# A change to a kernel

A Trainium2 kernel in raw Bass. Each change is traced through the code before it is run; then its result is given, and at the end why.

## The inputs

The reference program's inputs, by name, type and shape:

~~~text
r_dense_features: float32 [2048, 128]
ids: int32 [2048, 26]
tbl_0: float32 [1250, 128]
tbl_1: float32 [1000, 128]
tbl_2: float32 [1250, 128]
tbl_3: float32 [12500, 128]
tbl_4: float32 [12500, 128]
tbl_5: float32 [12500, 128]
tbl_6: float32 [12500, 128]
tbl_7: float32 [1250, 128]
tbl_8: float32 [12500, 128]
tbl_9: float32 [12500, 128]
tbl_10: float32 [1000, 128]
tbl_11: float32 [125000, 128]
tbl_12: float32 [1250, 128]
tbl_13: float32 [1000, 128]
tbl_14: float32 [1000, 128]
tbl_15: float32 [1000, 128]
tbl_16: float32 [1250, 128]
tbl_17: float32 [12500, 128]
tbl_18: float32 [1250, 128]
tbl_19: float32 [1250, 128]
tbl_20: float32 [1250, 128]
tbl_21: float32 [12500, 128]
tbl_22: float32 [1000, 128]
tbl_23: float32 [1250, 128]
tbl_24: float32 [1250, 128]
tbl_25: float32 [1250, 128]
W_top1: float32 [607, 512]
b_top1: float32 [512]
W_top2: float32 [512, 256]
b_top2: float32 [256]
W_top3: float32 [256, 1]
~~~

## The kernel

This version passes the check below. Parts that the changes do not touch are left out, as marked.

~~~python
from contextlib import ExitStack
import numpy as np
import concourse.bass as bass
from concourse import mybir
F32 = mybir.dt.float32
F32R = mybir.dt.float32r
I32 = mybir.dt.int32
ALU = mybir.AluOpType
ACT = mybir.ActivationFunctionType
P = 128
FEATURES = 26
VECTORS = FEATURES + 1
DIM = 128
BATCH = 2048
TILES = BATCH // P
TILES_PER_UNIT = 2
UNITS = TILES // TILES_PER_UNIT
UNIT = TILES_PER_UNIT * P
ONE_HOT = [1, 10, 13, 14, 15, 22, 0]
GATHERED = [f for f in range(FEATURES) if f not in ONE_HOT]
ONE_HOT_TABLES = len(ONE_HOT)
ORDER = [0] + [f + 1 for f in GATHERED] + [f + 1 for f in ONE_HOT]
TRANSPOSED = 1 + len(GATHERED)
PER_BANK = 4
BANKFULS = TRANSPOSED // PER_BANK
SLOT = 32
SAMPLES_PER_GROUP = P // SLOT
GROUPS = P // SAMPLES_PER_GROUP
UNIT_GROUPS = TILES_PER_UNIT * GROUPS
BATCH_GROUPS = 8
BATCHES = GROUPS // BATCH_GROUPS
ROW_STEP = VECTORS + 1
PAIR_J = VECTORS - 1
PAIR_K = (VECTORS - 1) // 2
PAIRS = VECTORS * (VECTORS - 1) // 2
PAIR_CHUNKS = 3
PAIR_ROWS = PAIRS // PAIR_CHUNKS
J_PER_CHUNK = PAIR_ROWS // PAIR_K
HIDDEN1 = 512
HIDDEN2 = 256
H1_CHUNKS = HIDDEN1 // P
H2_CHUNKS = HIDDEN2 // P
ONE_HOT_RING = 12
PREFILL = 8
BEFORE_SCORES = 10
# ... lines 46 to 68 left out
def dlrm_tower(nc, dense, ids, one_hot_ids, tables, w1, w2, mlp_columns, out):
# ... lines 70 to 80 left out
    w1_pairs = w1[2 * DIM :, :].rearrange("(c r) o -> r c o", r=PAIR_ROWS)
    products = nc.dram_tensor("products_scratch", [VECTORS * VECTORS, UNIT], F32).ap()
# ... lines 83 to 86 left out
    with ctx:
        def sb(name, shape, dt=F32):
            return ctx.enter_context(nc.sbuf_tensor(name, shape, dt))
        def pb(name, shape, dt=F32):
            return ctx.enter_context(nc.psum_tensor(name, shape, dt))
        def sem(name):
            return ctx.enter_context(nc.semaphore(name))
# ... lines 94 to 97 left out
        E = sb("E", [P, 2, TILES_PER_UNIT, P * SLOT])
# ... lines 99 to 106 left out
        dense_t = sb("dense_t", [P, 2, SAMPLES_PER_GROUP, TILES_PER_UNIT, GROUPS])
        pairs_t = sb("pairs_t", [P, PAIR_CHUNKS, UNIT])
        pairs_hi = sb("pairs_hi", [P, PAIR_CHUNKS, UNIT], F32R)
        pairs_lo = sb("pairs_lo", [P, PAIR_CHUNKS, UNIT], F32R)
        w1_dense = sb("w1_dense", [P, HIDDEN1])
        w1_pair_hi = sb("w1_pair_hi", [P, PAIR_CHUNKS, HIDDEN1], F32R)
        w1_pair_lo = sb("w1_pair_lo", [P, PAIR_CHUNKS, HIDDEN1], F32R)
# ... lines 114 to 118 left out
        b1_sb = columns[:, :H1_CHUNKS]
        b2_sb = columns[:, H1_CHUNKS : H1_CHUNKS + H2_CHUNKS]
        w3_sb = columns[:, H1_CHUNKS + H2_CHUNKS :]
        h1 = sb("h1", [P, H1_CHUNKS, UNIT])
        w1_dense_parts = h1[:].rearrange("p c x -> p (c x)").rearrange("p (h o) -> p h o", h=2)
        h2 = sb("h2", [P, H2_CHUNKS, TILES_PER_UNIT, P])
        scores = sb("scores", [P, TILES_PER_UNIT, P])
# ... lines 126 to 129 left out
        acc = [pb(f"acc{b}", [P, 2 * UNIT]) for b in range(2)]
# ... lines 131 to 147 left out
        mlp_done = sem("mlp_done")
        ones_ready = sem("ones_ready")
        partial_scores_done = sem("partial_scores_done")
        scores_done = sem("scores_done")
        acc_read = sem("acc_read")
        dots_done = [sem(f"dots_done{b}") for b in range(2)]
        dots_read = [sem(f"dots_read{b}") for b in range(2)]
        prods_stored = sem("prods_stored")
        pairs_landed = sem("pairs_landed")
        last_stored = sem("last_stored")
        last_landed = sem("last_landed")
        weights_landed = sem("weights_landed")
        w1_hi_done = sem("w1_hi_done")
        w1_ready = sem("w1_ready")
        pairs_hi_done = sem("pairs_hi_done")
        pairs_ready = sem("pairs_ready")
        out_stored = sem("out_stored")
        WEIGHT_LOADS = 4
        HIDDEN = H1_CHUNKS + H2_CHUNKS
        ACC_MLP = HIDDEN + 1
        PER_UNIT = ONE_HOT_TABLES + ACC_MLP
        assert PER_UNIT % 2 == 0
        def is_unit(u, which):
            return isinstance(u, int) and u == which
        def uses_before(u):
            return (u - 1) * PER_UNIT + (ONE_HOT_TABLES + len(early))
        def lookup_use(u, k):
            if is_unit(u, 0):
                return k
            if is_unit(u, 1) and k in early:
                return ONE_HOT_TABLES + k
            if k in late:
                return uses_before(u) + (k - late.start)
            return uses_before(u - 1) + (len(late) + k + HIDDEN * (k >= 1) + (k >= 2))
        def mlp_use(u):
            if is_unit(u, UNITS - 1):
                return mlp_use(u - 1) + ACC_MLP
            return uses_before(u + 1) + (len(late) + (0 if is_unit(u, UNITS - 2) else 1))
        def any_unit(u):
            return u if isinstance(u, int) else 3
        def lookup_bank(u, k):
            return acc[lookup_use(any_unit(u), k) % 2]
        def mlp_bank(u, i):
            return acc[(mlp_use(any_unit(u)) + i) % 2]
        def scores_bank(u):
            return mlp_bank(u, HIDDEN + (0 if is_unit(u, UNITS - 2) else 1))
        READS = BATCHES * TILES_PER_UNIT // 2
        def e_out(q, j, n0, n):
            v = E[:, q, j, :].rearrange("p (g s n) -> p n s g", n=SLOT, s=SAMPLES_PER_GROUP)
            return v[:, n0 : n0 + n, :, :]
        def last_bank(j, i):
            return acc[(mlp_use(UNITS - 1) + j * ACC_MLP + i) % 2]
        def ahead(engine, count):
            if not isinstance(count, int):
                engine.compute_val(count)
            return count
        def wait(engine, semaphore, count):
            if not (isinstance(count, int) and count == 0):
                engine.wait_ge(semaphore, count)
        def all_units(engine, unit):
            unit(0, 0)
            with engine.Fori(0, UNITS // 2 - 1) as pair:
                for q in (1, 0):
                    unit(pair * 2 + (2 - q), q)
            unit(UNITS - 1, 1)
        block = ctx.enter_context(nc.Block())
        def load_pairs(engine, part, cols, landed):
            if part < PAIR_CHUNKS:
                j0 = part * J_PER_CHUNK
                j1 = min(j0 + J_PER_CHUNK, PAIR_J)
                dst = pairs_t[0 : (j1 - j0) * PAIR_K, part, cols]
                src = products_diag[j0:j1, 1 : PAIR_K + 1, cols]
            else:
                main = (PAIR_J - (PAIR_CHUNKS - 1) * J_PER_CHUNK) * PAIR_K
                dst = pairs_t[main:PAIR_ROWS, PAIR_CHUNKS - 1, cols]
                src = products_diag[0 : PAIR_ROWS - main, PAIR_K + 1, cols]
            engine.dma_start(dst, src).then_inc(landed, 16)
        def store_tile(engine, j, s, stored):
            engine.dma_start(
                products_store_tile[:, :, j, s, :],
                prods[s * SLOT : s * SLOT + VECTORS, :, j * GROUPS : (j + 1) * GROUPS],
            ).then_inc(stored, 16)
        def pairs_hi_out(engine, mlps, cols):
            if mlps_landed := (UNITS * 64 + 32 if is_unit(mlps, UNITS) else None):
                engine.wait_ge(pairs_landed, mlps_landed)
                engine.wait_ge(last_landed, 32)
            else:
                engine.wait_ge(pairs_landed, (mlps + 1) * 64)
            nc.scalar.copy(pairs_hi[:PAIR_ROWS, :, cols], pairs_t[:PAIR_ROWS, :, cols]).then_inc(pairs_hi_done, 1)
        def pairs_lo_out(engine, mlps, cols):
            engine.wait_ge(pairs_hi_done, mlps + 1)
            nc.vector.tensor_tensor(
                pairs_lo[:PAIR_ROWS, :, cols], pairs_t[:PAIR_ROWS, :, cols],
                pairs_hi[:PAIR_ROWS, :, cols].bitcast(F32), ALU.subtract,
            ).then_inc(pairs_ready, 1)
        def move_last_tile(engine, first, stored, landed):
            for b in range(2):
                engine.wait_ge(dots_read[b], UNITS * READS)
            engine.wait_ge(pairs_landed, UNITS * 64)
            for s in range(first, SAMPLES_PER_GROUP, 2):
                store_tile(engine, 1, s, stored)
            engine.wait_ge(prods_stored, UNITS * 64 + 32)
            engine.wait_ge(last_stored, 32)
            engine.wait_ge(acc_read, mlp_use(UNITS - 2) + H1_CHUNKS)
            for part in range(first, PAIR_CHUNKS + 1, 2):
                load_pairs(engine, part, slice(P, UNIT), landed)
        @block.gpsimd
        def _(pool):
            nc.gpsimd.memset(identity[:], 0.0).then_inc(identity_blank, 1)
            for kind, chunks in enumerate(chunk_kinds):
                nc.gpsimd.iota(
                    row_number_i[:, kind, :chunks], pattern=[[1, chunks]], base=0, channel_multiplier=chunks
                ).then_inc(iota_done, 1)
            pool.wait_ge(identity_blank, 1)
            nc.gpsimd.affine_select(
                out=identity[:], in_=identity[:], compare_op=ALU.not_equal, fill=1.0, base=0,
                pattern=[[-1, P]], channel_multiplier=1,
            ).then_inc(identity_ready, 1)
            pool.wait_ge(ids_landed, 16)
            def unit(u, q):
                nc.gpsimd.tensor_copy(
                    idx[:, q, :], ids_all[:, bass.ds(u * (TILES_PER_UNIT * FEATURES), TILES_PER_UNIT * FEATURES)]
                ).then_inc(idx_ready, 1)
                idx_count = ahead(pool, u + 1)
                for j in range(TILES_PER_UNIT):
                    for i, f in enumerate(GATHERED):
                        n = i + 1
                        if n == 1 or n % PER_BANK == 0:
                            pool.wait_ge(ids_landed, 16)
                            if j == 0 and n == 1:
                                pool.wait_ge(idx_ready, idx_count)
                            wait(pool, turned_done[j][n // PER_BANK], u)
                        col = j * FEATURES + f
                        pool.indirect_dma_start(
                            out=rows[:, j, n, :], out_offset=None, in_=tables[f],
                            in_offset=bass.IndirectOffsetOnAxis(ap=idx[:, q, col : col + 1], axis=0),
                        ).then_inc(rows_landed[j][n // PER_BANK], 16)
            all_units(pool, unit)
            move_last_tile(pool, 1, last_stored, last_landed)
        @block.sync
        def _(sp):
            sp.dma_start(ids_all[:], ids_v).then_inc(ids_landed, 16)
            def load_spread(u, part):
                if not is_unit(u, 0):
                    made_count = ahead(sp, u * total_chunks if part else (u - 1) * total_chunks + early_chunks)
# ... lines 293 to 295 left out
                sp.dma_start(
                    ids_spread[part][:].rearrange("p k x -> p (k x)"),
                    one_hot_ids[bass.ds(u, 1), first * UNIT : (first + tables_here) * UNIT].partition_broadcast(P),
                ).then_inc(spread_landed[part], 16)
            def load_dense(u):
                if not (is_unit(u, 0)):
# ... lines 302 to 329 left out
            def unit(u, q):
                if not (is_unit(u, UNITS - 1)):
                    load_spread(u + 1, 1)
                    load_dense(u + 1)
                    load_spread(u + 2, 0)
                if is_unit(u, UNITS - 1):
                    return last_unit()
                dots_count = ahead(sp, (u + 1) * READS)
                pairs_count = ahead(sp, u * 64)
                for b in range(2):
                    sp.wait_ge(dots_read[b], dots_count)
                wait(sp, pairs_landed, pairs_count)
                for s in range(SAMPLES_PER_GROUP):
                    sp.dma_start(
                        products_store[:, :, s, :], prods[s * SLOT : s * SLOT + VECTORS, :, :]
                    ).then_inc(prods_stored, 16)
                free_count = mlp_use(u - 1) + H1_CHUNKS if not (is_unit(u, 0)) else 0
                free_count = ahead(sp, free_count)
                sp.wait_ge(prods_stored, (u + 1) * 64)
                wait(sp, acc_read, free_count)
                for part in range(PAIR_CHUNKS + 1):
                    load_pairs(sp, part, slice(0, UNIT), pairs_landed)
            def last_unit():
                u = UNITS - 1
                for b in range(2):
                    sp.wait_ge(dots_read[b], u * READS + READS // 2)
                sp.wait_ge(pairs_landed, u * 64)
                for s in range(SAMPLES_PER_GROUP):
                    store_tile(sp, 0, s, prods_stored)
                sp.wait_ge(prods_stored, (u + 1) * 64)
                sp.wait_ge(acc_read, mlp_use(u - 1) + H1_CHUNKS)
                for part in range(PAIR_CHUNKS + 1):
                    load_pairs(sp, part, slice(0, P), pairs_landed)
                move_last_tile(sp, 0, prods_stored, pairs_landed)
            all_units(sp, unit)
            sp.wait_ge(acc_read, mlp_use(UNITS - 1) + TILES_PER_UNIT * ACC_MLP)
            sp.dma_start(out_v, y[:]).then_inc(out_stored, 16)
            sp.wait_ge(out_stored, 16)
        def tile_steps(u, j):
            if j == 0:
                if is_unit(u, 0):
                    return
                lookups = [(u, k) for k in late]
                if not is_unit(u, UNITS - 1):
                    lookups.append((u + 1, 0))
                after_bankful = {0: 1, 2: 1, 3: 1, 4: len(lookups) - 3}
            else:
                if is_unit(u, UNITS - 1):
                    return
                lookups = [(u + 1, k) for k in early[0 if is_unit(u, 0) else 1 :]]
                after_bankful = {1: 1, 3: 1, 4: len(lookups) - 2}
            for g in range(BANKFULS):
                yield "turn", g
                for _ in range(after_bankful.get(g, 0)):
                    yield "look up", lookups.pop(0)
                if g == 1 and j == 1 and not is_unit(u, 0):
                    yield "scores", None
        def batch_quadrants(j, batch, b):
            g0 = j * GROUPS + batch * BATCH_GROUPS
            for s in range(SAMPLES_PER_GROUP):
                lo = s * SLOT
                src = dots[b][lo : lo + VECTORS, :, s * VECTORS : (s + 1) * VECTORS]
                dst = prods[lo : lo + VECTORS, :, g0 : g0 + BATCH_GROUPS].rearrange("p m g -> p g m")
                yield dst, src
        @block.scalar
        def _(act):
            def lookup_out(u, bank, q, k):
                act.wait_ge(one_hot_used, u * total_chunks + first_chunk[k] + chunks_of[k])
                n = TRANSPOSED + k
                for j in range(TILES_PER_UNIT):
                    dst = E[:, q, j, :].rearrange("p (g s n) -> p n s g", n=SLOT, s=SAMPLES_PER_GROUP)
                    last = nc.scalar.copy(
                        dst[:, n, :, :], bank[:, j * P : (j + 1) * P].rearrange("p (s g) -> p s g", g=GROUPS)
                    )
                last.then_inc(acc_read, 1)
            def turn_out(u, q, j, g):
                act.wait_ge(turned_done[j][g], u + 1)
                bank = (j * BANKFULS + g) % 2
                src = turned[bank][:, :, :].rearrange("p n (s g) -> p n s g", g=GROUPS)
                if g == 0:
                    nc.scalar.copy(dense_t[:, q, :, j, :], src[:, 0, :, :])
                nc.scalar.copy(e_out(q, j, g * PER_BANK, PER_BANK), src).then_inc(turned_read[bank], 1)
            def prologue_out(k):
                lookup_out(0, acc[k % 2], 0, k)
                if 1 <= k <= BANKFULS:
                    turn_out(0, 0, 0, k - 1)
            for k in range(ONE_HOT_TABLES):
                act.wait_ge(table_landed[k], 16)
                r, c, c0 = rows_of[k], chunks_of[k], first_chunk[k]
                nc.scalar.copy(
                    table_hi[:r, c0 : c0 + c, :], staging[:r, c0 : c0 + c, :]
                ).then_inc(hi_done, 1)
                if k >= 1:
                    prologue_out(k - 1)
            act.wait_ge(weights_landed, 16 * WEIGHT_LOADS)
            nc.scalar.copy(w1_pair_hi[:PAIR_ROWS], w1_pair).then_inc(w1_hi_done, 1)
            prologue_out(ONE_HOT_TABLES - 1)
            def hidden_out(u, done, bank, cols, after):
                act.wait_ge(weights_landed, 16 * WEIGHT_LOADS)
                n = cols.stop - cols.start
                for i in range(HIDDEN):
                    act.wait_ge(mlp_done, done + (i + 1))
                    src = bank(i)[:, :n]
                    if i < H1_CHUNKS:
                        last = nc.scalar.activation(h1[:, i, cols], src, ACT.Relu, bias=b1_sb[:, i : i + 1])
                    else:
                        c = i - H1_CHUNKS
                        if i == H1_CHUNKS:
                            wait(act, scores_done, u)
                        if n == UNIT:
                            dst = h2[:, c, :, :].rearrange("p j (s g) -> p s j g", g=GROUPS)
                            src = src.rearrange("p (s j g) -> p s j g", j=TILES_PER_UNIT, g=GROUPS)
                        else:
                            dst = h2[:, c, cols.start // P, :]
                        last = nc.scalar.activation(dst, src, ACT.Relu, bias=b2_sb[:, c : c + 1])
                    last.then_inc(acc_read, 1)
                    after(i)
            def score_out(done, bank, col, n):
                act.wait_ge(mlp_done, done + ACC_MLP)
                nc.scalar.copy(y[:, bass.ds(col, n)], bank[:, :n]).then_inc(acc_read, 1)
            def unit(u, q):
                def unit_score_out():
                    score_out((u - 1) * ACC_MLP, scores_bank(u - 1), (u - 1) * TILES_PER_UNIT, TILES_PER_UNIT)
                for j in range(TILES_PER_UNIT):
                    for kind, x in tile_steps(u, j):
                        if kind == "turn":
                            turn_out(u, q, j, x)
                        elif kind == "scores":
                            unit_score_out()
                        else:
                            to, k = x
                            lookup_out(to, lookup_bank(to, k), q if to is u else 1 - q, k)
                    if j == 0 and is_unit(u, 0):
                        act.wait_ge(w1_ready, 1)
                    elif j == 0:
                        act.wait_ge(prods_stored, u * 64)
                    for batch in range(0, BATCHES, 2):
                        act.wait_ge(dots_done[0], u * READS + ((j * BATCHES + batch) // 2 + 1))
                        for dst, src in batch_quadrants(j, batch, 0):
                            last = nc.scalar.copy(dst, src)
                        last.then_inc(dots_read[0], 1)
                        if j == 0 and batch == 0 and not is_unit(u, 0):
                            pairs_hi_out(act, u - 1, slice(0, UNIT))
                    if j == 0 and not is_unit(u, 0):
                        hidden_out(
                            u - 1, (u - 1) * ACC_MLP, lambda i: mlp_bank(u - 1, i), slice(0, UNIT),
                            lambda i: turn_out(u, q, 1, i) if is_unit(u, UNITS - 1) and i < BANKFULS else None,
                        )
                    if j == 1 and is_unit(u, UNITS - 1):
                        unit_score_out()
            def last_mlp_out(j):
                done = (UNITS - 1 + j) * ACC_MLP
                pairs_hi_out(act, UNITS - 1 + j, slice(j * P, (j + 1) * P))
                hidden_out(
                    UNITS - 1 + j, done, lambda i: last_bank(j, i), slice(j * P, (j + 1) * P), lambda i: None
                )
                score_out(done, last_bank(j, ACC_MLP - 1), (UNITS - 1) * TILES_PER_UNIT + j, 1)
            all_units(act, unit)
            for j in range(TILES_PER_UNIT):
                last_mlp_out(j)
        one_hot_order = [(k, c) for k in range(ONE_HOT_TABLES) for c in range(chunks_of[k])]
        def ring_used(u, i):
            last = i - ONE_HOT_RING
            if last < 0:
                last = max(x for x in range(total_chunks) if x % ONE_HOT_RING == i) - total_chunks
            return u * total_chunks + last + 1
        @block.vector
        def _(dve):
            def one_hots(u, first, end):
                for i in range(first, end):
                    k, c = one_hot_order[i]
                    r = rows_of[k]
                    if not (is_unit(u, 0) and i < ONE_HOT_RING):
                        dve.wait_ge(one_hot_used, ring_used(u, i))
                    kind = chunk_kinds.index(chunks_of[k])
                    nc.vector.tensor_scalar(
                        one_hot[:r, i % ONE_HOT_RING, :],
                        ids_spread[k in late][:r, k - late.start if k in late else k, :], row_number[:r, kind, c : c + 1],
                        None, ALU.is_equal,
                    ).then_inc(one_hot_ready, 1)
            def zero_pads(q):
                nc.vector.memset(
                    E[:, q, :, :].rearrange("p j (x n) -> p (j x) n", n=SLOT)[:, :, VECTORS:SLOT], 0.0
                ).then_inc(pads_zeroed, 1)
            def make_scores(mlps, read, tile):
                dve.wait_ge(acc_read, read)
                wait(dve, mlp_done, mlps * ACC_MLP)
                nc.vector.tensor_scalar(
                    scores[:, tile, :], h2[:, 0, tile, :], w3_sb[:, 0:1], None, ALU.mult
                ).then_inc(partial_scores_done, 1)
                dve.wait_ge(partial_scores_done, mlps + 1)
                nc.vector.scalar_tensor_tensor(
                    scores[:, tile, :], h2[:, 1, tile, :], w3_sb[:, 1:2], scores[:, tile, :], ALU.mult, ALU.add
                ).then_inc(scores_done, 1)
            nc.vector.memset(ones[:], 1.0).then_inc(ones_ready, 1)
            zero_pads(0)
            dve.wait_ge(iota_done, len(chunk_kinds))
            for kind, chunks in enumerate(chunk_kinds):
                nc.vector.tensor_copy(
                    row_number[:, kind, :chunks], row_number_i[:, kind, :chunks]
                ).then_inc(row_number_done, 1)
            dve.wait_ge(row_number_done, len(chunk_kinds))
            for k in range(ONE_HOT_TABLES):
                r, c, c0 = rows_of[k], chunks_of[k], first_chunk[k]
# ... lines 534 to 549 left out
            def unit(u, q):
                for j in range(TILES_PER_UNIT):
# ... lines 552 to 554 left out
                    elif j == 0:
                        one_hots(u, early_chunks + PREFILL, total_chunks)
                        if not is_unit(u, UNITS - 1):
                            dve.wait_ge(spread_landed[0], (u + 2) * 16)
                            made = first_chunk[1]
                            one_hots(u + 1, 0, made)
                    else:
                        if not (is_unit(u, 0) or is_unit(u, UNITS - 1)):
                            one_hots(u + 1, made, made + BEFORE_SCORES)
                            made += BEFORE_SCORES
                        if not is_unit(u, 0):
                            make_scores(u - 1, mlp_use(u - 1) + HIDDEN, slice(0, TILES_PER_UNIT))
                        if not is_unit(u, UNITS - 1):
                            one_hots(u + 1, made, early_chunks)
                    if j == 0 and is_unit(u, 0):
                        dve.wait_ge(w1_ready, 1)
                    elif j == 0:
                        dve.wait_ge(prods_stored, u * 64)
                    for batch in range(1, BATCHES, 2):
                        dve.wait_ge(dots_done[1], u * READS + ((j * BATCHES + batch) // 2 + 1))
                        for dst, src in batch_quadrants(j, batch, 1):
                            last = nc.vector.tensor_copy(dst, src)
                        last.then_inc(dots_read[1], 1)
                        if j == 0 and batch == 1 and not is_unit(u, 0):
                            pairs_lo_out(dve, u - 1, slice(0, UNIT))
                        if j == 1 and batch == 1 and not is_unit(u, UNITS - 1):
                            dve.wait_ge(spread_landed[1], (u + 2) * 16)
                            one_hots(u + 1, early_chunks, early_chunks + PREFILL)
                    if j == 0 and is_unit(u, 0):
                        dve.wait_ge(lo_done, ONE_HOT_TABLES)
                        zero_pads(1)
                        nc.vector.tensor_tensor(
                            w1_dense[:], w1_dense_parts[:, 0, :], w1_dense_parts[:, 1, :], ALU.add
                        ).then_inc(w1_ready, 1)
            all_units(dve, unit)
            for j in range(TILES_PER_UNIT):
                pairs_lo_out(dve, UNITS - 1 + j, slice(j * P, (j + 1) * P))
                make_scores(
                    UNITS - 1 + j, mlp_use(UNITS - 1) + j * ACC_MLP + HIDDEN, slice(j, j + 1)
                )
        @block.tensor
        def _(pe):
            def lookup(u, use, bank, k):
                c0 = first_chunk[k]
                if not (isinstance(use, int) and use < 2):
                    pe.wait_ge(acc_read, use - 1)
                for i in range(c0, c0 + chunks_of[k]):
                    r = rows_of[k]
                    pe.wait_ge(one_hot_ready, u * total_chunks + i + 1)
                    hot = one_hot[:r, i % ONE_HOT_RING, :]
                    nc.tensor.matmul(bank[:, :UNIT], table_hi[:r, i, :], hot, start=(i == c0), stop=False)
                    nc.tensor.matmul(
                        bank[:, :UNIT], table_lo[:r, i, :], hot, start=False, stop=(i == c0 + chunks_of[k] - 1)
                    ).then_inc(one_hot_used, 1)
            def turn(u, j, g):
                i = j * BANKFULS + g
                if g == 0:
                    pe.wait_ge(dense_landed, (u + 1) * 16)
                    pe.wait_ge(rows_landed[j][g], (u + 1) * (16 * (PER_BANK - 1)))
                else:
                    pe.wait_ge(rows_landed[j][g], (u + 1) * (16 * PER_BANK))
                wait(pe, turned_read[i % 2], u * BANKFULS + i // 2)
                for n in range(PER_BANK):
                    last = nc.tensor.transpose(
                        turned[i % 2][:, n, :], rows[:, j, g * PER_BANK + n, :], identity[:]
                    )
                last.then_inc(turned_done[j][g], 1)
# ... lines 622 to 628 left out
            def dot_products(u, q, j):
                if j == 0:
                    pe.wait_ge(acc_read, lookup_use(u, ONE_HOT_TABLES - 1) + 1)
                    pe.wait_ge(pads_zeroed, 1 if is_unit(u, 0) else 2)
                for b in range(2):
                    i = (j + 1) * BANKFULS
                    pe.wait_ge(turned_read[b], u * BANKFULS + (i + 1 - b) // 2)
                for batch in range(BATCHES):
                    b = batch % 2
                    wait(pe, dots_read[b], u * READS + (j * BATCHES + batch) // 2)
                    for x in range(BATCH_GROUPS):
                        at = (batch * BATCH_GROUPS + x) * P
                        four = E[:, q, j, at : at + P]
                        last = nc.tensor.matmul(
                            dots[b][: P - SLOT + VECTORS, x, : SAMPLES_PER_GROUP * VECTORS].rearrange(
                                "p (s m) -> p s m", m=VECTORS
                            ),
                            four[:, : P - SLOT + VECTORS],
                            four.rearrange("p (s m) -> p s m", m=SLOT)[:, :, :VECTORS],
                            start=True, stop=True,
                        )
                    last.then_inc(dots_done[b], 1)
            def hidden_layers(use, bank_of, mlps, dense_cols, cols, after):
                n = cols.stop - cols.start
                pe.wait_ge(w1_ready, 2)
                pe.wait_ge(weights_landed, 16 * WEIGHT_LOADS)
                for i in range(H1_CHUNKS):
                    bank = bank_of(i)[:, :n]
                    pe.wait_ge(acc_read, use + (i - 1))
                    outs = slice(i * P, (i + 1) * P)
                    nc.tensor.matmul(bank, w1_dense[:, outs], dense_cols, start=True, stop=False)
                    if i == 0:
                        pe.wait_ge(pairs_ready, mlps + 1)
                    for c in range(PAIR_CHUNKS):
                        pairs_of = [(w1_pair_hi, pairs_hi), (w1_pair_lo, pairs_hi), (w1_pair_hi, pairs_lo)]
                        for w, x in pairs_of:
                            last = nc.tensor.matmul(
                                bank, w[:PAIR_ROWS, c, outs], x[:PAIR_ROWS, c, cols],
                                start=False, stop=(c == PAIR_CHUNKS - 1 and x is pairs_lo),
                            )
                    last.then_inc(mlp_done, 1)
                    after(i)
                for i in range(H2_CHUNKS):
                    bank = bank_of(H1_CHUNKS + i)[:, :n]
                    for c in range(H1_CHUNKS):
                        pe.wait_ge(acc_read, use + (max(c + 1, H1_CHUNKS - 1) if i == 0 else H1_CHUNKS))
                        last = nc.tensor.matmul(
                            bank, w2_sb[:, c, i * P : (i + 1) * P], h1[:, c, cols],
                            start=(c == 0), stop=(c == H1_CHUNKS - 1),
                        )
                    last.then_inc(mlp_done, 1)
                    after(H1_CHUNKS + i)
            def sum_scores(mlps, bank, tiles):
                pe.wait_ge(scores_done, mlps)
                for x, j in enumerate(tiles):
                    last = nc.tensor.matmul(bank[:, x : x + 1], scores[:, j, :], ones[:], start=True, stop=True)
                last.then_inc(mlp_done, 1)
            def unit(u, q):
                for j in range(TILES_PER_UNIT):
                    for kind, x in tile_steps(u, j):
                        if kind == "turn":
                            turn(u, j, x)
                        elif kind == "scores":
                            sum_scores(u, scores_bank(u - 1), range(TILES_PER_UNIT))
                        else:
                            to, k = x
                            lookup(to, lookup_use(to, k), lookup_bank(to, k), k)
                    dot_products(u, q, j)
                    if j == 0 and not is_unit(u, 0):
                        hidden_layers(
                            mlp_use(u - 1), lambda i: mlp_bank(u - 1, i), u - 1,
                            dense_t[:, 1 - q, :, :, :].rearrange("p s j g -> p (s j g)"), slice(0, UNIT),
                            lambda i: turn(u, 1, i) if is_unit(u, UNITS - 1) and i < BANKFULS else None,
                        )
                    if j == 1 and is_unit(u, UNITS - 1):
                        sum_scores(u, scores_bank(u - 1), range(TILES_PER_UNIT))
            all_units(pe, unit)
            for j in range(TILES_PER_UNIT):
                hidden_layers(
                    mlp_use(UNITS - 1) + j * ACC_MLP, lambda i: last_bank(j, i), UNITS - 1 + j,
                    dense_t[:, 1, :, j, :], slice(j * P, (j + 1) * P), lambda i: None,
                )
                sum_scores(UNITS + j, last_bank(j, ACC_MLP - 1), range(j, j + 1))
def kernel(**inputs):
    import concourse.bacc as bacc
    from concourse.bass_utils import run_bass_kernel_spmd
# ... lines 715 to 729 left out
    ap = {
        name: nc.dram_tensor(name, a.shape, mybir.dt.from_np(a.dtype), kind="ExternalInput").ap()
        for name, a in placed.items()
    }
    out = nc.dram_tensor("out", (BATCH, 1), F32, kind="ExternalOutput").ap()
# ... lines 735 to 741 left out
~~~

## The check

Each version is built for the chip and then run in the instruction-level simulator with its race detector on. The run must end, and the outputs must be finite and agree with the reference within bounds. A version can fail by a data race, a semaphore race, a deadlock, NaN or inf, wrong values, a read of memory that it has not written, or a refusal by the build. The simulator fills memory that was never written with NaN and refuses most reads of bytes that still belong to an earlier tile.

## Change 1, to the kernel above

~~~diff
--- before.py
+++ after.py
@@ -119,6 +119,7 @@
         b1_sb = columns[:, :H1_CHUNKS]
         b2_sb = columns[:, H1_CHUNKS : H1_CHUNKS + H2_CHUNKS]
         w3_sb = columns[:, H1_CHUNKS + H2_CHUNKS :]
+        w1_last = E[:PAIR_ROWS, 0, 0, : PAIR_CHUNKS * HIDDEN1].rearrange("p (c o) -> p c o", c=PAIR_CHUNKS)
         h1 = sb("h1", [P, H1_CHUNKS, UNIT])
         w1_dense_parts = h1[:].rearrange("p c x -> p (c x)").rearrange("p (h o) -> p h o", h=2)
         h2 = sb("h2", [P, H2_CHUNKS, TILES_PER_UNIT, P])
@@ -159,6 +160,7 @@
         weights_landed = sem("weights_landed")
         w1_hi_done = sem("w1_hi_done")
         w1_ready = sem("w1_ready")
+        w1_last_landed = sem("w1_last_landed")
         pairs_hi_done = sem("pairs_hi_done")
         pairs_ready = sem("pairs_ready")
         out_stored = sem("out_stored")
@@ -180,8 +182,6 @@
                 return uses_before(u) + (k - late.start)
             return uses_before(u - 1) + (len(late) + k + HIDDEN * (k >= 1) + (k >= 2))
         def mlp_use(u):
-            if is_unit(u, UNITS - 1):
-                return mlp_use(u - 1) + ACC_MLP
             return uses_before(u + 1) + (len(late) + (0 if is_unit(u, UNITS - 2) else 1))
         def any_unit(u):
             return u if isinstance(u, int) else 3
@@ -190,13 +190,18 @@
         def mlp_bank(u, i):
             return acc[(mlp_use(any_unit(u)) + i) % 2]
         def scores_bank(u):
-            return mlp_bank(u, HIDDEN + (0 if is_unit(u, UNITS - 2) else 1))
+            return mlp_bank(u, HIDDEN + 1)
+        SCORES_AFTER = 2
+        def last_use(j, i):
+            return mlp_use(UNITS - 2) + (HIDDEN + j * ACC_MLP + i + (i >= SCORES_AFTER))
+        def last_scores_use(j):
+            return mlp_use(UNITS - 2) + (HIDDEN + j * ACC_MLP + (SCORES_AFTER if j < TILES_PER_UNIT else 0))
+        def last_done(use):
+            return use + 1 - mlp_use(UNITS - 2) + (UNITS - 2) * ACC_MLP
         READS = BATCHES * TILES_PER_UNIT // 2
         def e_out(q, j, n0, n):
             v = E[:, q, j, :].rearrange("p (g s n) -> p n s g", n=SLOT, s=SAMPLES_PER_GROUP)
             return v[:, n0 : n0 + n, :, :]
-        def last_bank(j, i):
-            return acc[(mlp_use(UNITS - 1) + j * ACC_MLP + i) % 2]
         def ahead(engine, count):
             if not isinstance(count, int):
                 engine.compute_val(count)
@@ -227,29 +232,16 @@
                 products_store_tile[:, :, j, s, :],
                 prods[s * SLOT : s * SLOT + VECTORS, :, j * GROUPS : (j + 1) * GROUPS],
             ).then_inc(stored, 16)
-        def pairs_hi_out(engine, mlps, cols):
-            if mlps_landed := (UNITS * 64 + 32 if is_unit(mlps, UNITS) else None):
-                engine.wait_ge(pairs_landed, mlps_landed)
-                engine.wait_ge(last_landed, 32)
-            else:
-                engine.wait_ge(pairs_landed, (mlps + 1) * 64)
-            nc.scalar.copy(pairs_hi[:PAIR_ROWS, :, cols], pairs_t[:PAIR_ROWS, :, cols]).then_inc(pairs_hi_done, 1)
-        def pairs_lo_out(engine, mlps, cols):
-            engine.wait_ge(pairs_hi_done, mlps + 1)
-            nc.vector.tensor_tensor(
-                pairs_lo[:PAIR_ROWS, :, cols], pairs_t[:PAIR_ROWS, :, cols],
-                pairs_hi[:PAIR_ROWS, :, cols].bitcast(F32), ALU.subtract,
-            ).then_inc(pairs_ready, 1)
-        def move_last_tile(engine, first, stored, landed):
+        def move_last_tile(engine, parts, stored, landed):
             for b in range(2):
                 engine.wait_ge(dots_read[b], UNITS * READS)
             engine.wait_ge(pairs_landed, UNITS * 64)
-            for s in range(first, SAMPLES_PER_GROUP, 2):
+            for s in parts:
                 store_tile(engine, 1, s, stored)
-            engine.wait_ge(prods_stored, UNITS * 64 + 32)
-            engine.wait_ge(last_stored, 32)
+            engine.wait_ge(prods_stored, UNITS * 64 + 48)
+            engine.wait_ge(last_stored, 16)
             engine.wait_ge(acc_read, mlp_use(UNITS - 2) + H1_CHUNKS)
-            for part in range(first, PAIR_CHUNKS + 1, 2):
+            for part in parts:
                 load_pairs(engine, part, slice(P, UNIT), landed)
         @block.gpsimd
         def _(pool):
@@ -283,7 +275,7 @@
                             in_offset=bass.IndirectOffsetOnAxis(ap=idx[:, q, col : col + 1], axis=0),
                         ).then_inc(rows_landed[j][n // PER_BANK], 16)
             all_units(pool, unit)
-            move_last_tile(pool, 1, last_stored, last_landed)
+            move_last_tile(pool, [3], last_stored, last_landed)
         @block.sync
         def _(sp):
             sp.dma_start(ids_all[:], ids_v).then_inc(ids_landed, 16)
@@ -352,6 +344,9 @@
             def last_unit():
                 u = UNITS - 1
                 for b in range(2):
+                    sp.wait_ge(dots_done[b], u * READS)
+                sp.dma_start(w1_last, w1_pairs).then_inc(w1_last_landed, 16)
+                for b in range(2):
                     sp.wait_ge(dots_read[b], u * READS + READS // 2)
                 sp.wait_ge(pairs_landed, u * 64)
                 for s in range(SAMPLES_PER_GROUP):
@@ -360,9 +355,9 @@
                 sp.wait_ge(acc_read, mlp_use(u - 1) + H1_CHUNKS)
                 for part in range(PAIR_CHUNKS + 1):
                     load_pairs(sp, part, slice(0, P), pairs_landed)
-                move_last_tile(sp, 0, prods_stored, pairs_landed)
+                move_last_tile(sp, [0, 1, 2], prods_stored, pairs_landed)
             all_units(sp, unit)
-            sp.wait_ge(acc_read, mlp_use(UNITS - 1) + TILES_PER_UNIT * ACC_MLP)
+            sp.wait_ge(acc_read, last_scores_use(TILES_PER_UNIT) + 1)
             sp.dma_start(out_v, y[:]).then_inc(out_stored, 16)
             sp.wait_ge(out_stored, 16)
         def tile_steps(u, j):
@@ -384,6 +379,8 @@
                     yield "look up", lookups.pop(0)
                 if g == 1 and j == 1 and not is_unit(u, 0):
                     yield "scores", None
+        def turns_after(i):
+            return [] if i >= H1_CHUNKS else [i, *range(H1_CHUNKS, BANKFULS)] if i == H1_CHUNKS - 1 else [i]
         def batch_quadrants(j, batch, b):
             g0 = j * GROUPS + batch * BATCH_GROUPS
             for s in range(SAMPLES_PER_GROUP):
@@ -424,18 +421,18 @@
             act.wait_ge(weights_landed, 16 * WEIGHT_LOADS)
             nc.scalar.copy(w1_pair_hi[:PAIR_ROWS], w1_pair).then_inc(w1_hi_done, 1)
             prologue_out(ONE_HOT_TABLES - 1)
-            def hidden_out(u, done, bank, cols, after):
+            def hidden_out(mlps, done, bank, cols, hidden, after):
                 act.wait_ge(weights_landed, 16 * WEIGHT_LOADS)
                 n = cols.stop - cols.start
-                for i in range(HIDDEN):
-                    act.wait_ge(mlp_done, done + (i + 1))
+                for i in hidden:
+                    act.wait_ge(mlp_done, done(i))
                     src = bank(i)[:, :n]
                     if i < H1_CHUNKS:
                         last = nc.scalar.activation(h1[:, i, cols], src, ACT.Relu, bias=b1_sb[:, i : i + 1])
                     else:
                         c = i - H1_CHUNKS
                         if i == H1_CHUNKS:
-                            wait(act, scores_done, u)
+                            wait(act, scores_done, mlps)
                         if n == UNIT:
                             dst = h2[:, c, :, :].rearrange("p j (s g) -> p s j g", g=GROUPS)
                             src = src.rearrange("p (s j g) -> p s j g", j=TILES_PER_UNIT, g=GROUPS)
@@ -445,17 +442,17 @@
                     last.then_inc(acc_read, 1)
                     after(i)
             def score_out(done, bank, col, n):
-                act.wait_ge(mlp_done, done + ACC_MLP)
+                act.wait_ge(mlp_done, done)
                 nc.scalar.copy(y[:, bass.ds(col, n)], bank[:, :n]).then_inc(acc_read, 1)
             def unit(u, q):
-                def unit_score_out():
-                    score_out((u - 1) * ACC_MLP, scores_bank(u - 1), (u - 1) * TILES_PER_UNIT, TILES_PER_UNIT)
                 for j in range(TILES_PER_UNIT):
                     for kind, x in tile_steps(u, j):
                         if kind == "turn":
                             turn_out(u, q, j, x)
                         elif kind == "scores":
-                            unit_score_out()
+                            score_out(
+                                u * ACC_MLP, scores_bank(u - 1), (u - 1) * TILES_PER_UNIT, TILES_PER_UNIT
+                            )
                         else:
                             to, k = x
                             lookup_out(to, lookup_bank(to, k), q if to is u else 1 - q, k)
@@ -469,24 +466,39 @@
                             last = nc.scalar.copy(dst, src)
                         last.then_inc(dots_read[0], 1)
                         if j == 0 and batch == 0 and not is_unit(u, 0):
-                            pairs_hi_out(act, u - 1, slice(0, UNIT))
+                            act.wait_ge(pairs_landed, u * 64)
+                            nc.scalar.copy(pairs_hi[:PAIR_ROWS], pairs_t[:PAIR_ROWS]).then_inc(pairs_hi_done, 1)
                     if j == 0 and not is_unit(u, 0):
-                        hidden_out(
-                            u - 1, (u - 1) * ACC_MLP, lambda i: mlp_bank(u - 1, i), slice(0, UNIT),
-                            lambda i: turn_out(u, q, 1, i) if is_unit(u, UNITS - 1) and i < BANKFULS else None,
-                        )
-                    if j == 1 and is_unit(u, UNITS - 1):
-                        unit_score_out()
+                        unit_hidden_out(u, q, range(H1_CHUNKS))
+                    if j == (1 if is_unit(u, UNITS - 1) else 0) and not is_unit(u, 0):
+                        unit_hidden_out(u, q, range(H1_CHUNKS, HIDDEN))
+            def unit_hidden_out(u, q, hidden):
+                def after(i):
+                    if is_unit(u, UNITS - 1):
+                        for g in turns_after(i):
+                            turn_out(u, q, 1, g)
+                hidden_out(
+                    u - 1, lambda i: (u - 1) * ACC_MLP + (i + 1), lambda i: mlp_bank(u - 1, i), slice(0, UNIT),
+                    hidden, after,
+                )
             def last_mlp_out(j):
-                done = (UNITS - 1 + j) * ACC_MLP
-                pairs_hi_out(act, UNITS - 1 + j, slice(j * P, (j + 1) * P))
+                def after(i):
+                    if i == SCORES_AFTER - 1:
+                        last_score_out(j)
                 hidden_out(
-                    UNITS - 1 + j, done, lambda i: last_bank(j, i), slice(j * P, (j + 1) * P), lambda i: None
+                    UNITS - 1 + j, lambda i: last_done(last_use(j, i)), lambda i: acc[last_use(j, i) % 2],
+                    slice(j * P, (j + 1) * P), range(HIDDEN), after,
                 )
-                score_out(done, last_bank(j, ACC_MLP - 1), (UNITS - 1) * TILES_PER_UNIT + j, 1)
+            def last_score_out(j):
+                use = last_scores_use(j)
+                col, n = ((UNITS - 2) * TILES_PER_UNIT, TILES_PER_UNIT) if j == 0 else (
+                    (UNITS - 1) * TILES_PER_UNIT + (j - 1), 1
+                )
+                score_out(last_done(use), acc[use % 2], col, n)
             all_units(act, unit)
             for j in range(TILES_PER_UNIT):
                 last_mlp_out(j)
+            last_score_out(TILES_PER_UNIT)
         one_hot_order = [(k, c) for k in range(ONE_HOT_TABLES) for c in range(chunks_of[k])]
         def ring_used(u, i):
             last = i - ONE_HOT_RING
@@ -511,9 +523,9 @@
                 nc.vector.memset(
                     E[:, q, :, :].rearrange("p j (x n) -> p (j x) n", n=SLOT)[:, :, VECTORS:SLOT], 0.0
                 ).then_inc(pads_zeroed, 1)
-            def make_scores(mlps, read, tile):
+            def make_scores(mlps, read, done, tile):
                 dve.wait_ge(acc_read, read)
-                wait(dve, mlp_done, mlps * ACC_MLP)
+                wait(dve, mlp_done, done)
                 nc.vector.tensor_scalar(
                     scores[:, tile, :], h2[:, 0, tile, :], w3_sb[:, 0:1], None, ALU.mult
                 ).then_inc(partial_scores_done, 1)
@@ -562,8 +574,9 @@
                         if not (is_unit(u, 0) or is_unit(u, UNITS - 1)):
                             one_hots(u + 1, made, made + BEFORE_SCORES)
                             made += BEFORE_SCORES
-                        if not is_unit(u, 0):
-                            make_scores(u - 1, mlp_use(u - 1) + HIDDEN, slice(0, TILES_PER_UNIT))
+                            make_scores(
+                                u - 1, mlp_use(u - 1) + HIDDEN, (u - 1) * ACC_MLP, slice(0, TILES_PER_UNIT)
+                            )
                         if not is_unit(u, UNITS - 1):
                             one_hots(u + 1, made, early_chunks)
                     if j == 0 and is_unit(u, 0):
@@ -576,7 +589,11 @@
                             last = nc.vector.tensor_copy(dst, src)
                         last.then_inc(dots_read[1], 1)
                         if j == 0 and batch == 1 and not is_unit(u, 0):
-                            pairs_lo_out(dve, u - 1, slice(0, UNIT))
+                            dve.wait_ge(pairs_hi_done, u)
+                            nc.vector.tensor_tensor(
+                                pairs_lo[:PAIR_ROWS], pairs_t[:PAIR_ROWS], pairs_hi[:PAIR_ROWS].bitcast(F32),
+                                ALU.subtract,
+                            ).then_inc(pairs_ready, 1)
                         if j == 1 and batch == 1 and not is_unit(u, UNITS - 1):
                             dve.wait_ge(spread_landed[1], (u + 2) * 16)
                             one_hots(u + 1, early_chunks, early_chunks + PREFILL)
@@ -587,10 +604,11 @@
                             w1_dense[:], w1_dense_parts[:, 0, :], w1_dense_parts[:, 1, :], ALU.add
                         ).then_inc(w1_ready, 1)
             all_units(dve, unit)
+            u = UNITS - 2
+            make_scores(u, mlp_use(u) + HIDDEN, u * ACC_MLP, slice(0, TILES_PER_UNIT))
             for j in range(TILES_PER_UNIT):
-                pairs_lo_out(dve, UNITS - 1 + j, slice(j * P, (j + 1) * P))
                 make_scores(
-                    UNITS - 1 + j, mlp_use(UNITS - 1) + j * ACC_MLP + HIDDEN, slice(j, j + 1)
+                    UNITS - 1 + j, last_use(j, HIDDEN - 1) + 1, last_done(last_scores_use(j)), slice(j, j + 1)
                 )
         @block.tensor
         def _(pe):
@@ -648,36 +666,57 @@
                             start=True, stop=True,
                         )
                     last.then_inc(dots_done[b], 1)
-            def hidden_layers(use, bank_of, mlps, dense_cols, cols, after):
-                n = cols.stop - cols.start
+            def unit_use(u):
+                return lambda i: mlp_use(u) + i
+            def first_layer(use, bank_of, dense_cols, add_pairs, n, after):
                 pe.wait_ge(w1_ready, 2)
                 pe.wait_ge(weights_landed, 16 * WEIGHT_LOADS)
                 for i in range(H1_CHUNKS):
                     bank = bank_of(i)[:, :n]
-                    pe.wait_ge(acc_read, use + (i - 1))
+                    pe.wait_ge(acc_read, use(i) - 1)
                     outs = slice(i * P, (i + 1) * P)
                     nc.tensor.matmul(bank, w1_dense[:, outs], dense_cols, start=True, stop=False)
+                    add_pairs(i, bank, outs).then_inc(mlp_done, 1)
+                    after(i)
+            def split_pairs(mlps):
+                def add(i, bank, outs):
                     if i == 0:
                         pe.wait_ge(pairs_ready, mlps + 1)
                     for c in range(PAIR_CHUNKS):
-                        pairs_of = [(w1_pair_hi, pairs_hi), (w1_pair_lo, pairs_hi), (w1_pair_hi, pairs_lo)]
-                        for w, x in pairs_of:
+                        for w, x in ((w1_pair_hi, pairs_hi), (w1_pair_lo, pairs_hi), (w1_pair_hi, pairs_lo)):
                             last = nc.tensor.matmul(
-                                bank, w[:PAIR_ROWS, c, outs], x[:PAIR_ROWS, c, cols],
+                                bank, w[:PAIR_ROWS, c, outs], x[:PAIR_ROWS, c, :],
                                 start=False, stop=(c == PAIR_CHUNKS - 1 and x is pairs_lo),
                             )
-                    last.then_inc(mlp_done, 1)
-                    after(i)
+                    return last
+                return add
+            def whole_pairs(j):
+                def add(i, bank, outs):
+                    if i == 0:
+                        pe.wait_ge(w1_last_landed, 16)
+                        pe.wait_ge(pairs_landed, UNITS * 64 + j * 48)
+                        if j == 1:
+                            pe.wait_ge(last_landed, 16)
+                    for c in range(PAIR_CHUNKS):
+                        last = nc.tensor.matmul(
+                            bank, w1_last[:, c, outs], pairs_t[:PAIR_ROWS, c, j * P : (j + 1) * P],
+                            start=False, stop=(c == PAIR_CHUNKS - 1),
+                        )
+                    return last
+                return add
+            def second_layer(use, bank_of, cols):
+                n = cols.stop - cols.start
                 for i in range(H2_CHUNKS):
                     bank = bank_of(H1_CHUNKS + i)[:, :n]
+                    pe.wait_ge(acc_read, use(H1_CHUNKS + i) - 1)
                     for c in range(H1_CHUNKS):
-                        pe.wait_ge(acc_read, use + (max(c + 1, H1_CHUNKS - 1) if i == 0 else H1_CHUNKS))
+                        if i == 0 and c == H1_CHUNKS - 1:
+                            pe.wait_ge(acc_read, use(c) + 1)
                         last = nc.tensor.matmul(
                             bank, w2_sb[:, c, i * P : (i + 1) * P], h1[:, c, cols],
                             start=(c == 0), stop=(c == H1_CHUNKS - 1),
                         )
                     last.then_inc(mlp_done, 1)
-                    after(H1_CHUNKS + i)
             def sum_scores(mlps, bank, tiles):
                 pe.wait_ge(scores_done, mlps)
                 for x, j in enumerate(tiles):
@@ -695,20 +734,29 @@
                             lookup(to, lookup_use(to, k), lookup_bank(to, k), k)
                     dot_products(u, q, j)
                     if j == 0 and not is_unit(u, 0):
-                        hidden_layers(
-                            mlp_use(u - 1), lambda i: mlp_bank(u - 1, i), u - 1,
-                            dense_t[:, 1 - q, :, :, :].rearrange("p s j g -> p (s j g)"), slice(0, UNIT),
-                            lambda i: turn(u, 1, i) if is_unit(u, UNITS - 1) and i < BANKFULS else None,
+                        first_layer(
+                            unit_use(u - 1), lambda i: mlp_bank(u - 1, i),
+                            dense_t[:, 1 - q, :, :, :].rearrange("p s j g -> p (s j g)"),
+                            split_pairs(u - 1), UNIT, lambda i: turns_between(u, i),
                         )
-                    if j == 1 and is_unit(u, UNITS - 1):
-                        sum_scores(u, scores_bank(u - 1), range(TILES_PER_UNIT))
+                    if j == (1 if is_unit(u, UNITS - 1) else 0) and not is_unit(u, 0):
+                        second_layer(unit_use(u - 1), lambda i: mlp_bank(u - 1, i), slice(0, UNIT))
+            def turns_between(u, i):
+                if is_unit(u, UNITS - 1):
+                    for g in turns_after(i):
+                        turn(u, 1, g)
+            def last_scores(j):
+                use = last_scores_use(j)
+                pe.wait_ge(acc_read, use - 1)
+                sum_scores(UNITS - 1 + j, acc[use % 2], range(TILES_PER_UNIT) if j == 0 else range(j - 1, j))
             all_units(pe, unit)
             for j in range(TILES_PER_UNIT):
-                hidden_layers(
-                    mlp_use(UNITS - 1) + j * ACC_MLP, lambda i: last_bank(j, i), UNITS - 1 + j,
-                    dense_t[:, 1, :, j, :], slice(j * P, (j + 1) * P), lambda i: None,
+                first_layer(
+                    lambda i: last_use(j, i), lambda i: acc[last_use(j, i) % 2], dense_t[:, 1, :, j, :], whole_pairs(j), P,
+                    lambda i: last_scores(j) if i == SCORES_AFTER - 1 else None,
                 )
-                sum_scores(UNITS + j, last_bank(j, ACC_MLP - 1), range(j, j + 1))
+                second_layer(lambda i: last_use(j, i), lambda i: acc[last_use(j, i) % 2], slice(j * P, (j + 1) * P))
+            last_scores(TILES_PER_UNIT)
 def kernel(**inputs):
     import concourse.bacc as bacc
     from concourse.bass_utils import run_bass_kernel_spmd
~~~

### Trace

1. Diff in order.
   - `w1_last`: fp32 view of `E`, partitions 0-116, q=0, j=0, first 1536 elements. New semaphore `w1_last_landed`.
   - `mlp_use` loses its last-unit case. `scores_bank` is fixed at `HIDDEN + 1`. `last_use`, `last_scores_use` and `last_done` replace `last_bank`.
   - The pair helpers go. `move_last_tile` splits parts as SP [0,1,2] and Pool [3].
   - `last_unit` on SP loads `w1_last`. The final SP wait changes.
   - ACT: `hidden_out` is split in two, `turns_after` is added, and last scores come after hidden chunk 1.
   - DVE: unit 7 drops `make_scores`; it runs after the units. The last pair subtractions go.
   - PE: `first_layer`, `split_pairs`, `whole_pairs`, `second_layer` and `last_scores`.

2. Constants. GROUPS=32, BATCHES=4 and READS=4. BANKFULS=20/4=5, H1_CHUNKS=4, HIDDEN=6, ACC_MLP=7 and PER_UNIT=14. PAIR_ROWS=117 and UNITS=8. `w1_last` needs 3*512=1536 of 4096 elements, so it fits. Source `w1_pairs` is r,c,o = 117,3,512 with the same shape. The host ordering in `pair_rows` is left out and unchanged.

3. Is E[q=0] free when SP overwrites it? The loop gives odd units q=1 and even units q=0, so unit 6 has q=0 and unit 7 has q=1. SP waits `dots_done[b] >= u * READS` = 28 for both b, which is all dot products of units 0-6. Those waited for `turned_read`, `acc_read` and `pads_zeroed`, so ACT and DVE writes are behind them. In unit 7 the late lookups have `to is u`, hence q=1; no lookup for unit 8 exists. Turns write q=1. Nothing touches q=0 afterwards. SP already waited for `dots_read` 28 in unit 6, so the new wait cannot hold it up.

4. Does PE read `w1_last` early? `whole_pairs` waits `w1_last_landed` 16 at i=0 of each tile. One DMA increments it by 16. Both operands are plain fp32 in SBUF starting at partition 0, width 128, in one bank. They join the fp32 dense matmul's group: start on dense, stop at c=2.

5. Use numbers. Let M = mlp_use(6) = uses_before(7)+len(late). Unit 7 does the late lookups, then first layer M..M+3 and second M+4, M+5. Tile 0: M+6, M+7, scores M+8, then M+9..M+12. Tile 1: M+13, M+14, scores M+15, then M+16..M+19. Final scores are M+20. ACT drains in the same order, giving acc_read M+21, equal to SP's `last_scores_use(2) + 1`.
   A middle unit: late lookups, lookup (u+1,0), six hidden uses, lookup k=1, scores at mlp_use+7. `HIDDEN + 1` is right there, and unit 7 no longer calls `scores_bank`.

6. mlp_done. Before mlp 6 it is 42; hidden brings 48. `last_done(use)` = use+1-M+42: M+6 gives 49, M+8 gives 51, M+15 gives 58, M+20 gives 63. PE increments in that order, one each.

7. Can a bank be overwritten before being read? Each PE group waits `use - 1`, meaning use-2 has been read. Tile 0 scores at M+8 wait M+7; chunk 2 at M+9 waits M+8. In-unit `sum_scores` has no acc_read wait, but `scores_done` follows DVE's wait for mlp_use+6, which covers mlp_use+5, the same bank. Bank parity comes from the same use number on PE and ACT.

8. Second layer data. `use(4)-1` for mlp 6 is M+3, so h1 chunks 0-2 are written; chunk 3 waits M+4. For tile 0, `use(4)-1`=M+10 covers chunk 2 at M+9, and `use(3)+1`=M+11 covers chunk 3. ACT's next h1 write needs mlp_done 49, after mlp 6's second layer at 48; the Trainium skill says matmuls complete in program order.

9. Does moving mlp 6's second layer behind dot_products(7, q, 1) deadlock? `turns_after` gives [0],[1],[2],[3,4], so all five turns precede the dots on both PE and ACT. Turn g=4 (i=9, bank 1) waits turned_read[1] of 39, met by ACT's turn g=2 after chunk 2. Turn g=3 waits 39 on bank 0, met by g=1. The dots wait 40 on each, met by g=3 and g=4 before ACT's j=1 batch copies. ACT then does chunks 4 and 5, matching PE.

10. Scores. DVE makes mlps 0-5 in units 1-6, then 6, 7 and 8. For 6 it waits acc_read M+6 and mlp_done 42. PE's last_scores(0) waits scores_done 7; ACT had already reached M+6 on mlp 6's hidden outputs, so no cycle. For 7 DVE waits M+13 and 51, so the mlp 6 sum has read both tiles of `scores`. For 8 it waits M+20 and 58.
   h2: ACT waits scores_done 7 before tile 0's chunk 4 and 8 before tile 1's. DVE has then read the old h2. Satisfied by the work just listed.
   y columns are 12-13, 14 and 15, after earlier units' 0-11.

11. Pairs. Does a DMA overwrite pairs_t under a reader? Tile 0 loads wait acc_read M+4. PE's mlp 6 first layer waited pairs_ready 7, which follows DVE's subtraction and ACT's copy. Tile 1 loads hit columns 128-255, while PE reads 0-127 for tile 0. The dropped `pairs_hi_done` and `pairs_ready` waits belonged to copies that no longer exist.

12. DMA counts. pairs_landed reaches 512 after tile 0; SP and Pool both wait 512 before tile 1, so increments do not mix. SP's three loads give 560, and `UNITS * 64 + j * 48` matches. Pool's part 3 gives last_landed 16. Stores: SP s=0,1,2 take prods_stored from 512 to 560, Pool s=3 gives last_stored 16; both queues wait for both before loading. Parts 0-2 plus part 3 (rows 104-116 of chunk 2) cover all 117 rows. The products scratch is rewritten only after pairs_landed 512.

13. Names. `unit_hidden_out`, `turns_between`, `last_score_out` and `last_scores` are defined before `all_units` runs. Lambdas over j run inside their iteration. DVE's `made` in unit 0 comes from lines left out and its use is unchanged. `load_dense` is partly left out; the printed lines give no dependence on the altered helpers.

14. Weighing. Uses, mlp_done, scores_done and DMA totals all agree, and no cycle was found. The riskiest access is the `w1_last` DMA into `E`, closed by `sp.wait_ge(dots_done[b], u * READS)` and unit 7 using q=1 only. The remaining doubt lies in hidden aliases. A pass is forecast.

Verdict before the run: it passes the check (chance of passing: 90 in 100).

### Result

The version passed the check.

## Why change 1 passed

A near version failed with a data race:

~~~text
PsumBankConflict: PSUM bank conflict (core 0): PE WRITE(acc0) and the earlier Activation READ(acc0) both use PSUM bank 6, partitions 0-31, and nothing orders them: the earlier instruction is Activation instruction #400 and engine PE is only synchronized with Activation instructions through #399.
Prior Instruction I-1272 : ACT Activation wait:S[mlp_done]>=49 out=[dt.float32@h1_set:[[1024, 128], [1, 128]]] in=[dt.float32@acc0_set:[[512, 128], [1, 128]], dt.float32@columns_set:[[8, 128], [1, 1]], 1, 0] func=ActivationFunctionType.Relu  update:S[acc_read]++1
[cut]
~~~

From that version to this one:

~~~diff
--- before.py
+++ after.py
@@ -748,4 +748,5 @@
             def last_scores(j):
                 use = last_scores_use(j)
+                pe.wait_ge(acc_read, use - 1)
                 sum_scores(UNITS - 1 + j, acc[use % 2], range(TILES_PER_UNIT) if j == 0 else range(j - 1, j))
             all_units(pe, unit)
~~~

The easiest place to break is the new `last_scores`. For tile 0 it puts mlp 6's score sum between hidden chunks 1 and 2.

Let M be `mlp_use(UNITS - 2)`. The sum is use M+8, so it shares a PSUM bank with tile 0's chunk 0 at use M+6. ACT must have read that chunk first.

In the near version only `scores_done` stood before the sum. DVE's `make_scores` for mlp 6 waits for `acc_read` M+6, which covers uses up to M+5. PE's own wait before chunk 1, `use(i) - 1`, is also M+6. Both fall one short.

The message shows exactly this. PE's write to acc0 is not ordered after Activation #400, whose `mlp_done>=49` is `last_done(M+6)`, and PE is synchronized only through #399. The line that differs, `pe.wait_ge(acc_read, use - 1)`, asks for M+7, which ACT posts when that read ends.

The earlier in-unit sums need no such line. They sit at `mlp_use` + 7, and the DVE wait for `mlp_use` + 6 already covers `mlp_use` + 5, the previous use of that bank.

The deciding rule comes from the message: two engines' accesses to one PSUM bank and the same partitions must be ordered. The Trainium skill's PSUM page also calls for keeping engines apart by bank and quadrant.

The trace in hindsight. The forecast was right. Step 7 decided it: "Tile 0 scores at M+8 wait M+7" is the wait that the near version lacks, and the same step explains why the in-unit sums need none. Steps 5 and 6 give the numbers it rests on, and the near message's 49 agrees with step 6.

Step 2 took the host ordering in `pair_rows` from left-out lines, step 13 did so for `made` in unit 0, and both steps 13 and 14 left a doubt about hidden lines or aliases. The pass settles these for the simulator's check. A chip run is not run.

To carry over. When a matmul group is inserted between others that alternate two PSUM banks, number the uses again and check that PE waits for the read of the use two before it. A wait on another engine's semaphore may cover one use too few.
